# Q/K/V projections moved to split f32r matmuls, with a new prologue SBUF layout, in-place input norm and an earlier start of the expert-weight work

A Trainium2 kernel in raw Bass, reviewed for correctness before it was run.

## The reference

~~~python
import numpy as np
import jax
import jax.numpy as jnp
def _softmax(x, axis=-1):
    return jax.nn.softmax(x, axis=axis)
def _gelu(x):
    return jax.nn.gelu(x, approximate=True)
def _silu(x):
    return jax.nn.silu(x)
def _sigmoid(x):
    return jax.nn.sigmoid(x)
def _layernorm(x, axis=-1, eps=1e-05):
    m = jnp.mean(x, axis=axis, keepdims=True)
    v = jnp.var(x, axis=axis, keepdims=True)
    return (x - m) / jnp.sqrt(v + eps)
def _scatter_add(tgt, idx, src, axis=0):
    return tgt.at[idx].add(src)
def _segment_sum(src, seg, n):
    return jax.ops.segment_sum(src, seg, n)
kernel_name = 'mk_seq_preln_d1_jaxref_r8_dae108'
def setup_inputs(seed: int=0):
    np.random.seed(seed)
    _w = jnp.asarray
    def _L0_attn_setup():
        import jax, jax.numpy as jnp
        import numpy as np
        HIDDEN = 512
        HEADS = 32
        D_K = HIDDEN // HEADS
        key = jax.random.key(seed)
        ks = jax.random.split(key, 5)
        scale = 1.0 / np.sqrt(HIDDEN)
        x = jax.random.normal(ks[0], (2, 256, HIDDEN), dtype=jnp.float32)
        w_q = jax.random.uniform(ks[1], (HIDDEN, HIDDEN), jnp.float32, -scale, scale)
        w_k = jax.random.uniform(ks[2], (HIDDEN, HIDDEN), jnp.float32, -scale, scale)
        w_v = jax.random.uniform(ks[3], (HIDDEN, HIDDEN), jnp.float32, -scale, scale)
        w_o = jax.random.uniform(ks[4], (HIDDEN, HIDDEN), jnp.float32, -scale, scale)
        return {'x': x, 'w_q': w_q, 'w_k': w_k, 'w_v': w_v, 'w_o': w_o}
    _L0_attn_in = _L0_attn_setup()
    def _L0_ffn_setup():
        import jax, jax.numpy as jnp
        import numpy as np
        H, F, E, K = (512, 800, 8, 2)
        B, S = (1, 64)
        key = jax.random.key(seed)
        k0, k1, k2, k3, k4 = jax.random.split(key, 5)
        x = jax.random.normal(k0, (B, S, H), dtype=jnp.float32)
        gate_w = jax.random.normal(k1, (E, H), dtype=jnp.float32) * 0.02
        w1 = jax.random.normal(k2, (E, F, H), dtype=jnp.float32) * 0.02
        w3 = jax.random.normal(k3, (E, F, H), dtype=jnp.float32) * 0.02
        w2 = jax.random.normal(k4, (E, H, F), dtype=jnp.float32) * 0.02
        return {'x': x, 'gate_w': gate_w, 'w1': w1, 'w2': w2, 'w3': w3}
    _L0_ffn_in = _L0_ffn_setup()
    _d = {'L0_attn_x': _L0_attn_in['x'], 'L0_attn_w_q': _L0_attn_in['w_q'], 'L0_attn_w_k': _L0_attn_in['w_k'], 'L0_attn_w_v': _L0_attn_in['w_v'], 'L0_attn_w_o': _L0_attn_in['w_o'], 'L0_ffn_gate_w': _L0_ffn_in['gate_w'], 'L0_ffn_w1': _L0_ffn_in['w1'], 'L0_ffn_w2': _L0_ffn_in['w2'], 'L0_ffn_w3': _L0_ffn_in['w3']}
    _x0 = _d['L0_attn_x']
    _d['L0_attn_x'] = jax.random.normal(jax.random.fold_in(jax.random.key(seed), 1), (2, 512, 512), dtype=_x0.dtype)
    del _x0
    return _d
def reference(L0_attn_x, L0_attn_w_q, L0_attn_w_k, L0_attn_w_v, L0_attn_w_o, L0_ffn_gate_w, L0_ffn_w1, L0_ffn_w2, L0_ffn_w3):
    def _L0_attn_ref(x, w_q, w_k, w_v, w_o):
        import jax, jax.numpy as jnp
        import numpy as np
        HIDDEN = 512
        HEADS = 32
        D_K = HIDDEN // HEADS
        B, S, _ = x.shape
        def proj(w):
            y = jnp.einsum('bsd,ed->bse', x, w)
            return y.reshape(B, S, HEADS, D_K).transpose(0, 2, 1, 3)
        q, k, v = (proj(w_q), proj(w_k), proj(w_v))
        scores = jnp.einsum('bhqd,bhkd->bhqk', q, k) / jnp.sqrt(jnp.float32(D_K))
        attn = jax.nn.softmax(scores, axis=-1)
        out = jnp.einsum('bhqk,bhkd->bhqd', attn, v)
        out = out.transpose(0, 2, 1, 3).reshape(B, S, HIDDEN)
        return jnp.einsum('bse,oe->bso', out, w_o)
    def _L0_ffn_ref(x, gate_w, w1, w2, w3):
        import jax, jax.numpy as jnp
        import numpy as np
        H, F, E, K = (512, 800, 8, 2)
        B, S = (1, 64)
        b, s, h = x.shape
        xt = x.reshape(-1, h)
        T = xt.shape[0]
        logits = xt @ gate_w.T
        probs = jax.nn.softmax(logits, axis=-1)
        top_vals, top_idx = jax.lax.top_k(probs, K)
        top_vals = top_vals / jnp.sum(top_vals, axis=-1, keepdims=True)
        w_full = jnp.zeros((T, E), dtype=xt.dtype).at[jnp.arange(T)[:, None], top_idx].add(top_vals)
        h1 = jnp.einsum('th,efh->tef', xt, w1)
        h3 = jnp.einsum('th,efh->tef', xt, w3)
        act = jax.nn.silu(h1) * h3
        expert_out = jnp.einsum('tef,ehf->teh', act, w2)
        y = jnp.einsum('te,teh->th', w_full, expert_out)
        return y.reshape(b, s, h)
    x = L0_attn_x
    x = x + _L0_attn_ref(_layernorm(x, axis=-1), L0_attn_w_q, L0_attn_w_k, L0_attn_w_v, L0_attn_w_o)
    x = x + _L0_ffn_ref(_layernorm(x, axis=-1), L0_ffn_gate_w, L0_ffn_w1, L0_ffn_w2, L0_ffn_w3)
    return x
_drawn_inputs = setup_inputs
def setup_inputs(seed=0):
    import zlib
    import numpy as np
    out = dict(_drawn_inputs(seed))
    spreads = {}
    factors = {'L0_attn_w_q': 5.831,
     'L0_attn_w_k': 4.907,
     'L0_attn_w_v': 3.023,
     'L0_attn_w_o': 3.0,
     'L0_ffn_gate_w': 3.956,
     'L0_ffn_w1': 3.502,
     'L0_ffn_w2': 3.421,
     'L0_ffn_w3': 3.413}
    for name, (base, spread) in spreads.items():
        noise = np.random.default_rng([zlib.crc32(name.encode()), seed]).standard_normal(out[name].shape)
        drawn = base * np.exp(spread * noise) if base else spread * noise
        out[name] = jnp.asarray(drawn.astype(out[name].dtype))
    for name, factor in factors.items():
        out[name] = (out[name] * factor).astype(out[name].dtype)
    return out
~~~

## The kernel before

This version passed the check below.

Parts that the change does not touch are left out, as marked.

~~~python
import concourse.bass as bass
from concourse import mybir
from contextlib import ExitStack
P = 128
B, S, HID = 2, 512, 512
NH, D = 32, 16
T = B * S
NT = T // P
TPB = S // P
HC = HID // P
E, F, TOPK = 8, 800, 2
FH = F // 2
FC = -(-F // P)
FTAIL = F - (FC - 1) * P
GH = 4
NG = B * NH // GH
UNITS = 8
PROD = 3
ROWS = PROD * D
MROW = 64 + ROWS
RING = 3
MT = (T * TOPK - E) // P + E
EPS = 1e-5
def moe_layer(nc: bass.Bass, x, wq, wk, wv, wo, gw, w13, w2, w2t, out):
    f32, f32r, bf16 = mybir.dt.float32, mybir.dt.float32r, mybir.dt.bfloat16
    i32, u32 = mybir.dt.int32, mybir.dt.uint32
    ALU, ACT, AX = mybir.AluOpType, mybir.ActivationFunctionType, mybir.AxisListType
    xn2_dram = nc.dram_tensor("xn2_rows", [T, HID], f32, kind="Internal").ap()
    ctx = ExitStack()
    with ctx:
        def sem(name):
            return ctx.enter_context(nc.semaphore(name))
        def sb(c, name, shape, dt=f32):
            return c.enter_context(nc.sbuf_tensor(name, shape, dt))
# ... lines 35 to 47 left out
        dump_1 = sb(ctx, "dump_1", [P, 1])
        gw_sb = sb(ctx, "gw_sb", [P, HC, E])
        proj = ExitStack()
        q_hi = sb(proj, "q_hi", [P, NT, S], f32r)
        q_lo = sb(proj, "q_lo", [P, NT, S], f32r)
        k_hi = sb(proj, "k_hi", [P, NT, S], f32r)
        k_lo = sb(proj, "k_lo", [P, NT, S], f32r)
        o_all = q_hi[:, :, :].bitcast(f32)
        wo_sb = q_lo[:, 0:HC, :].bitcast(f32)
        att = ExitStack()
        q_shape, k_shape = [P, 2, 4, S], [P, 4, S]
        q0 = sb(att, "q_stack0", q_shape, f32r)
        k0 = sb(att, "k_stack0", k_shape, f32r)
        k1 = sb(att, "k_stack1", k_shape, f32r)
        v_ones = sb(att, "v_ones", [P, NT, NH, D, 2])
        sum_rec = sb(att, "sum_rec", [P, 2, GH * S // P])
        rec_row = sb(att, "rec_row", [P, S])
        pro = ExitStack()
        x_sb = sb(pro, "x_sb", [P, NT, HID])
        xn_sb = sb(pro, "xn_sb", [P, TPB, HID])
        xnT = sb(pro, "xnT", [P, HC, T])
        wq_sb = sb(pro, "wq_sb", [P, HC, HID])
        wk_sb = sb(pro, "wk_sb", [P, HC, HID])
        wv_sb = sb(pro, "wv_sb", [P, HC, HID])
        pro.close()
        q1 = sb(att, "q_stack1", q_shape, f32r)
        q2 = sb(att, "q_stack2", q_shape, f32r)
        k2 = sb(att, "k_stack2", k_shape, f32r)
        qs, ks = (q0, q1, q2), (k0, k1, k2)
        probs_t = sb(att, "probs_t", [P, 2, GH, S])
        o_raw = sb(att, "o_raw", [P, 2, S])
        rec_all = sb(att, "rec_all", [P, S])
        o_norm = sb(att, "o_norm", [P, 2, S])
        att.close()
        proj.close()
        w13_hi = sb(ctx, "w13_hi", [P, 4, HC, FH], f32r)
        w13_lo = sb(ctx, "w13_lo", [P, 4, HC, FH], f32r)
        w2_hi = sb(ctx, "w2_hi", [P, FC, HID], f32r)
        x1 = sb(ctx, "x1", [P, NT, HID])
# ... lines 87 to 137 left out
        new_f = sb(ctx, "new_f", [P, MT])
        new_i = sb(ctx, "new_i", [P, MT], i32)
        ps4 = ctx.enter_context(nc.psum_tensor("ps4", [P, 4, 512], f32))
        ps2 = ctx.enter_context(nc.psum_tensor("ps2", [P, 2, 512], f32))
        ps_o = ctx.enter_context(nc.psum_tensor("ps_o", [P, 512], f32))
        ps_m = ctx.enter_context(nc.psum_tensor("ps_m", [P, 512], f32))
        banks = [ps4[:, i, :] for i in range(4)] + [ps2[:, i, :] for i in range(2)] + [ps_o[:, :], ps_m[:, :]]
        NB = len(banks)
        s_x = [sem(f"s_x{b}") for b in range(B)]
        s_wq, s_wk, s_wv, s_wo, s_gw = (sem(n) for n in ("s_wq", "s_wk", "s_wv", "s_wo", "s_gw"))
        s_const = sem("s_const")
        s_dve = sem("s_dve")
        s_var, s_std = sem("s_var"), sem("s_std")
        s_xn = sem("s_xn")
        s_job = sem("s_job")
        s_ja = sem("s_ja")
        s_jd = sem("s_jd")
        s_stack = [sem(f"s_stack{r}") for r in range(RING)]
        s_row = [sem(f"s_row{r}") for r in range(4)]
# ... lines 157 to 189 left out
        N_CONST = 10
        jobs = []
        for b in range(B):
            jobs += [("t", b, i) for i in range(TPB)]
            jobs += [(kind, b, i) for kind in "qk" for i in range(HC)]
            jobs += [("v", b, i) for i in range(TPB)]
        n_of = {j: n for n, j in enumerate(jobs)}
        a_count = [n + 1 for n in range(len(jobs))]
        d_count, c = [], 0
        for j in jobs:
            c += j[0] in "qk"
            d_count.append(c)
        def job_read(eng, n):
            if jobs[n][0] in "qk":
                eng.wait_ge(s_jd, d_count[n])
            eng.wait_ge(s_ja, a_count[n])
        def head_at(g, j):
            at = (g // 2) % RING
            return qs[at][:, j % 2, 2 * (g % 2) + j // 2, :], ks[at][:, 2 * (g % 2) + j // 2, :]
        def scores_at(u2):
            j, qt = divmod(u2, TPB)
            return j, qt, (j % 2) * 8 + (j // 2) * TPB + qt
        turns = []
# ... lines 213 to 226 left out
                if what in ("maxima", "projection", "router"):
                    eng.wait_ge({"maxima": s_mr, "projection": s_res, "router": s_t2e}[what], before + 1)
                else:
                    eng.wait_ge(s_mx, before * 16 + what + 1)
        block = ctx.enter_context(nc.Block())
        @block.sync
        def _(sp):
            x_t = x.rearrange("(n p) h -> p n h", p=P)
            sp.dma_start(x_sb[:, 0:TPB, :], x_t[:, 0:TPB, :]).then_inc(s_x[0], 16)
            sp.dma_start(wq_sb[:, :, :], wq.rearrange("p (c e) -> p c e", c=HC)).then_inc(s_wq, 16)
            sp.dma_start(wk_sb[:, :, :], wk.rearrange("p (c e) -> p c e", c=HC)).then_inc(s_wk, 16)
            sp.dma_start(x_sb[:, TPB:NT, :], x_t[:, TPB:NT, :]).then_inc(s_x[1], 16)
            sp.dma_start(wv_sb[:, :, :], wv.rearrange("p (c e) -> p c e", c=HC)).then_inc(s_wv, 16)
            sp.wait_ge(s_zero, 3)
            sp.dma_start(out[T:T + P, :], rec_row[:, :]).then_inc(s_init, 16)
            for s in range(-4, NG + 2):
                g = s + 1
                if 0 <= g < NG:
                    sp.wait_ge(s_mr, g + 1)
                    for par in range(2):
                        sp.dma_start(qs[(g // 2) % RING][MROW:MROW + 1, par, 2 * (g % 2):2 * (g % 2) + 2, :].bitcast(f32)
                                     .rearrange("a p (t c) -> a (p t) c", c=P),
# ... lines 249 to 262 left out
                if pair < NG // 2:
                    at = pair % RING
                    if s % 2 == 0:
                        sp.wait_ge(s_ones, 2 * min(pair + 1, RING))
                        if pair >= RING:
                            sp.wait_ge(s_st, UNITS * (2 * (pair - RING) + 2))
                        last = ("k", pair // HC, pair % HC)
                        sp.wait_ge(s_jd, d_count[n_of[last]])
                    par = s % 2
                    for part, (qsrc, ksrc) in enumerate(((q_hi, k_hi), (q_lo, k_hi), (q_hi, k_lo))):
                        dst = slice(64 * par + D * part, 64 * par + D * (part + 1))
                        for to, frm in ((qs[at][dst, par, :, :], qsrc), (ks[at][dst, :, :], ksrc)):
                            sp.dma_start(to.bitcast(f32),
                                         frm[64 * par:64 * par + 64, pair, :].bitcast(f32)).then_inc(s_stack[at], 16)
                g = s - 2
                if g >= 0:
# ... lines 279 to 281 left out
                if g == 8:
                    sp.dma_start(wo_sb, wo.rearrange("p (c e) -> p c e", c=HC)).then_inc(s_wo, 16)
                    sp.dma_start(gw_sb[:, :, :], gw.rearrange("p (c e) -> p c e", c=HC)).then_inc(s_gw, 16)
                if s in (NG - 2, NG - 1):
                    b = s - (NG - 2)
                    sp.wait_ge(s_st, UNITS * (NG - 2))
                    sp.dma_start(x1[:, b * TPB:(b + 1) * TPB, :], x_t[:, b * TPB:(b + 1) * TPB, :]).then_inc(s_x[b], 16)
            sp.wait_ge(s_pv, TPB * NG)
            sp.wait_ge(s_on, NG)
# ... lines 291 to 298 left out
            def load2(e, cond):
                sp.dma_start(w2_sb[:, 0:FC - 1, :].rearrange("p c f -> p (c f)"),
                             w2[bass.ds(e, 1), :, :].rearrange("a p n -> (a p) n"), cond=cond).then_inc(s_w2, 16)
                sp.dma_start(w2_sb[0:FTAIL, FC - 1, :],
                             w2t[bass.ds(e, 1), :, :].rearrange("a p n -> (a p) n"), cond=cond).then_inc(s_w2, 16)
# ... lines 304 to 319 left out
            for b in range(B):
                sp.wait_ge(s_xn2, TPB * (b + 1))
                sp.dma_start(xn2_dram.rearrange("(n p) h -> p n h", p=P)[:, b * TPB:(b + 1) * TPB, :],
                             xn2[:, b * TPB:(b + 1) * TPB, :]).then_inc(s_rows, 16)
            sp.dma_start(out[0:T, :].rearrange("(n p) h -> p n h", p=P), x1[:, :, :]).then_inc(s_init, 16)
            sp.wait_ge(s_slot, 1)
            e, new = of_tile(0)
            for q in range(4):
# ... lines 328 to 341 left out
        def _(pool):
            pool.memset(ident[:, :], 0.0).then_inc(s_zero, 1)
            pool.memset(before_b[:, :], 1.0).then_inc(s_zero, 1)
            pool.memset(rec_row[:, :], 0.0).then_inc(s_zero, 1)
# ... lines 346 to 360 left out
            pool.iota(row_i[:, :], pattern=[[1, P]], base=0, channel_multiplier=0).then_inc(s_const, 1)
            pool.iota(token_1[:, :], pattern=[[P, NT]], base=1, channel_multiplier=1,
                      allow_small_or_imprecise_dtypes=True).then_inc(s_const, 1)
            pool.iota(dump_1[:, :], pattern=[[0, 1]], base=T + 1, channel_multiplier=1,
                      allow_small_or_imprecise_dtypes=True).then_inc(s_const, 1)
            pool.memset(e_before[:, :, :], 1.0).then_inc(s_zt, 1)
            pool.wait_ge(s_zt, 1)
            pool.affine_select(out=e_before[:, :, :], in_=e_before[:, :, :], compare_op=ALU.is_gt, fill=0.0,
                               base=0, pattern=[[1, E], [-1, E]], channel_multiplier=0).then_inc(s_const, 1)
            pool.wait_ge(s_job, n_of[("t", 1, TPB - 1)] + 1)
            prepare(1)
            pool.wait_ge(s_job, len(jobs))
            prepare(2)
            for g in range(NG):
                pool.wait_ge(s_sh, g + 1)
                if g >= 2:
                    pool.wait_ge(s_oc[g % 2], 16 * (g // 2))
                pool.tensor_tensor(o_norm[:, g % 2, :], o_raw[:, g % 2, :], rec_all[:, :],
                                   ALU.mult).then_inc(s_on, 1)
            pool.wait_ge(s_pv, TPB * NG)
            pool.memset(w2_sb[:, FC - 1, :], 0.0).then_inc(s_tail, 1)
# ... lines 382 to 385 left out
            def number(now, rows, i):
                return pool.tensor_copy(now[:, :], rows[:, bass.ds(i, 1)]).then_inc(s_now, 1)
            def rows_in():
                pool.indirect_dma_start(
                    out=xg[:, :], out_offset=None, in_=xn2_dram[:, :],
                    in_offset=bass.IndirectOffsetOnAxis(ap=from_now[:, 0:1], axis=0)).then_inc(s_xg, 16)
            def add_rows():
                pool.indirect_dma_start(
                    out=out[:, :], out_offset=bass.IndirectOffsetOnAxis(ap=to_now[:, 0:1], axis=0),
                    in_=y_sb[:, :], in_offset=None, compute_op=ALU.add).then_inc(s_add, 16)
            def split2(c0, c1):
                return pool.tensor_tensor(w2_lo[:, c0:c1, :], w2_sb[:, c0:c1, :], w2_hi[:, c0:c1, :].bitcast(f32),
                                          ALU.subtract)
            def split13(i):
                pool.wait_ge(s_hi13, 4 * i + 4)
                c = HC - 1
                pool.tensor_tensor(w13_lo[:, 3, c, :], w13_sb[:, 3, c, :], w13_hi[:, 3, c, :].bitcast(f32),
                                   ALU.subtract).then_inc(s_lo13p, 1)
            pool.wait_ge(s_where, 1)
            pool.wait_ge(s_rows, 16 * B)
            for i in range(3):
# ... lines 407 to 435 left out
                pool.wait_ge(s_ye, i)
                if i < MT:
                    pool.wait_ge(s_hi2, 2 * i + 2)
                    split2(FC // 2, FC).then_inc(s_lo2[1], 1)
                add_rows()
                pool.wait_ge(s_add, 16 * i)
        @block.tensor
        def _(pe):
            pe.wait_ge(s_const, N_CONST)
            for n, (kind, b, i) in enumerate(jobs):
                if n >= NB:
                    job_read(pe, n - NB)
                o = banks[n % NB]
                if kind == "t":
                    pe.wait_ge(s_xn, b * TPB + i + 1)
                    for c in range(HC):
                        last = pe.transpose(o[:, c * P:(c + 1) * P], xn_sb[:, i, c * P:(c + 1) * P], ident[:, :])
                elif kind in "qk":
                    w = wq_sb if kind == "q" else wk_sb
                    pe.wait_ge(s_wq if kind == "q" else s_wk, 16)
                    pe.wait_ge(s_ja, a_count[n_of[("t", b, TPB - 1)]])
                    for c in range(HC):
                        last = pe.matmul(o, w[:, c, i * P:(i + 1) * P], xnT[:, c, b * S:(b + 1) * S],
                                         start=(c == 0), stop=(c == HC - 1))
                else:
                    pe.wait_ge(s_wv, 16)
                    t0 = b * S + i * P
                    for c in range(HC):
                        last = pe.matmul(o, xnT[:, c, t0:t0 + P], wv_sb[:, c, :],
                                         start=(c == 0), stop=(c == HC - 1))
                last.then_inc(s_job, 1)
            for n in range(len(jobs) - NB, len(jobs)):
                job_read(pe, n)
            def pv(g, kc):
                if not 0 <= g < NG:
                    return
                pe.wait_ge(s_ex, UNITS * g + 2 * (kc + 1))
                if kc == 0 and g >= 1:
                    pe.wait_ge(s_or, g)
                for j in range(GH):
                    last = pe.matmul(ps_o[32 * j:32 * j + 32, :],
                                     v_ones[:, (g // 8) * TPB + kc, (g % 8) * GH + j, :, :].rearrange("p d o -> p (d o)"),
                                     probs_t[:, kc % 2, j, :], start=(kc == 0), stop=(kc == TPB - 1),
                                     tile_position=(0, 32 * j))
                last.then_inc(s_pv, 1)
            def max_t(g):
                pe.wait_ge(s_mx, 16 * (g + 1))
                max_bank_free(pe, g, "maxima")
                pe.transpose(max_bank(g, "maxima")[0:4 * GH, 0:P], neg_max[:, g % 2, :], ident[:, :]).then_inc(s_mt, 1)
            def key_max(g, u2):
                if g >= NG:
# ... lines 487 to 492 left out
            def scores(g, u):
# ... lines 494 to 499 left out
                for c in range(2):
                    q, k = head_at(g, 2 * half + c)
                    last = pe.matmul(ps4[:, 2 * (n % 2) + c, :], k[0:MROW + 1, kc * P:(kc + 1) * P],
                                     q[0:MROW + 1, :], start=True, stop=True)
                last.then_inc(s_st, 1)
            def project(o, t, c0, c1):
                b, qt = divmod(t, TPB)
# ... lines 507 to 513 left out
            def projection(t):
                pe.wait_ge(s_wo, 16)
                packed(NG // B)
                max_bank_free(pe, t, "projection")
# ... lines 518 to 546 left out
            for t in range(TPB, NT):
                project(ps4[:, t % TPB, :], t, HC - 1, HC).then_inc(s_op, 1)
            pe.wait_ge(s_gw, 16)
            pe.wait_ge(s_or, NG)
            for b in range(B):
                tiles = range(b * TPB, (b + 1) * TPB)
                for t in tiles:
                    pe.wait_ge(s_xn2, t + 1)
                    max_bank_free(pe, t, "router")
                    o = max_bank(t, "router")
                    for c in range(HC):
                        last = pe.transpose(o[:, c * P:(c + 1) * P], xn2[:, t, c * P:(c + 1) * P], ident[:, :])
                    last.then_inc(s_t2, 1)
                for t in tiles:
                    pe.wait_ge(s_t2e, t + 1)
                    for c in range(HC):
                        last = pe.matmul(ps_o[:, t * E:(t + 1) * E], xn2T[:, t % TPB, c, :], gw_sb[:, c, :],
                                         start=(c == 0), stop=(c == HC - 1))
                    last.then_inc(s_lg, 1)
            pe.wait_ge(s_pick, 1)
            pk = picks[:, :, :].rearrange("p t e -> p (t e)")
# ... lines 568 to 571 left out
            for t in range(NT):
                last = pe.matmul(ps2[:, 0, 0:E], ones_b[:, :], pk[:, t * E:(t + 1) * E],
                                 start=(t == 0), stop=(t == NT - 1))
            last.then_inc(s_rank, 1)
            for k in range(TOPK):
                pe.wait_ge(s_hot, k + 1)
                for t in range(NT):
                    last = pe.matmul(ps4[:, 0, 0:2 * MT], row_hot[:, k, t, :],
                                     of_slot[:, k, t, :, :].rearrange("p a m -> p (a m)"),
                                     start=(k == 0 and t == 0), stop=(k == TOPK - 1 and t == NT - 1))
            last.then_inc(s_inv, 1)
            def rows_in(i):
                pe.wait_ge(s_xg, 16 * (i + 1))
                for c in range(HC):
                    last = pe.transpose(ps_m[:, c * P:(c + 1) * P], xg[:, c * P:(c + 1) * P], ident[:, :])
                last.then_inc(s_xt, 1)
            def three(o, x_hi, x_lo, w_hi, w_lo, start, stop):
                pe.matmul(o, x_hi, w_hi, start=start, stop=False)
                pe.matmul(o, x_hi, w_lo, start=False, stop=False)
                return pe.matmul(o, x_lo, w_hi, start=False, stop=stop)
            def up(i):
                pe.wait_ge(s_xl, i + 1)
                for q in range(4):
                    pe.wait_ge(s_lo13, 4 * i + q + 1)
                    if q == 3:
                        pe.wait_ge(s_lo13p, i + 1)
                    if not (isinstance(i, int) and i == 0) and q in (0, 2):
                        pe.wait_ge((s_silu, s_act)[q // 2], i)
                    for c in range(HC):
                        last = three(ps4[:, q, 0:FH], xgT_hi[:, c, :], xgT_lo[:, c, :], w13_hi[:, q, c, :],
                                     w13_lo[:, q, c, :], c == 0, c == HC - 1)
                    last.then_inc(s_up, 1)
            def down(i):
                pe.wait_ge(s_al, i + 1)
                if not (isinstance(i, int) and i == 0):
                    pe.wait_ge(s_ye, i)
                for c in range(FC):
# ... lines 609 to 613 left out
                    if c in (FC // 2 - 1, FC - 1):
                        last.then_inc(s_down, 1)
            def inner_t(i):
                pe.wait_ge(s_act, i + 1)
                for c in range(FC):
                    k = P if c < FC - 1 else FTAIL
                    last = pe.transpose(ps2[0:k, c // 4, (c % 4) * P:(c % 4 + 1) * P],
                                        act[:, c * P:c * P + k], ident[:, :])
                last.then_inc(s_at, 1)
            rows_in(0)
            up(0)
# ... lines 625 to 631 left out
            up(MT - 1)
            down(MT - 2)
            inner_t(MT - 1)
            down(MT - 1)
        @block.scalar
        def _(a):
            def root(n, t0):
                a.wait_ge(s_var, n)
                a.activation(rstd[:, t0:t0 + TPB], rstd[:, t0:t0 + TPB], ACT.Sqrt).then_inc(s_std, 1)
            for b in range(B):
                root(b + 1, b * TPB)
            for n, (kind, b, i) in enumerate(jobs):
                o = banks[n % NB]
                a.wait_ge(s_job, n + 1)
                if kind == "t":
                    t0 = b * S + i * P
                    a.activation(xnT[:, :, t0:t0 + P], o.rearrange("p (c t) -> p c t", c=HC), ACT.Copy).then_inc(s_ja, 1)
                elif kind == "v":
                    a.activation(v_ones[:, b * TPB + i, :, :, 0], o.rearrange("p (h d) -> p h d", d=D),
                                 ACT.Copy).then_inc(s_ja, 1)
                else:
                    hi = q_hi if kind == "q" else k_hi
                    a.activation(hi[:, b * HC + i, :], o, ACT.Copy).then_inc(s_ja, 1)
            for s in range(-2, NG + 1):
                for u in range(UNITS):
                    g = s + 1
                    if u == 0 and 0 <= g < NG:
# ... lines 659 to 661 left out
                        a.activation(max_rows[:, g % 2, :], max_bank(g, "maxima")[0:4 * GH, 0:P],
                                     ACT.Copy).then_inc(s_mr, 1)
                    g = s - 1
                    if u == 2 and g >= 0:
                        a.wait_ge(s_pv, TPB * (g + 1))
                        if g >= 2:
                            a.wait_ge(s_so[g % 2], 16 * (g // 2))
                            a.wait_ge(s_on, g - 1)
                        a.activation(o_raw[:, g % 2, :], ps_o[:, :], ACT.Copy).then_inc(s_or, 1)
                    if 0 <= s < NG:
                        n = s * UNITS + u
# ... lines 673 to 679 left out
            for t in range(NT):
# ... lines 681 to 685 left out
                a.activation(xn2T[:, t % TPB, :, :], max_bank(t, "router").rearrange("p (c t) -> p c t", c=HC),
                             ACT.Copy).then_inc(s_t2e, 1)
            a.wait_ge(s_lsh, 1)
            a.activation(pe_[:, :, :], lsh[:, :, :], ACT.Exp).then_inc(s_lex, 1)
            def split13(i, q):
                a.wait_ge(s_w13[q], 16 * (i + 2))
                if not (isinstance(i, int) and i == 0):
                    a.wait_ge(s_up, 4 * i + q - 3)
                a.activation(w13_hi[:, q, :, :], w13_sb[:, q, :, :], ACT.Copy).then_inc(s_hi13, 1)
            def split2(i, h):
                a.wait_ge(s_w2, 32 * (i + 2))
                if not (isinstance(i, int) and i == 0):
                    a.wait_ge(s_down, 2 * i + h - 1)
                c = slice(FC // 2, FC) if h else slice(0, FC // 2)
                a.activation(w2_hi[:, c, :], w2_sb[:, c, :], ACT.Copy).then_inc(s_hi2, 1)
            def silu(i):
                a.wait_ge(s_up, 4 * i + 2)
# ... lines 703 to 706 left out
            def rows_hi(i):
                a.wait_ge(s_xt, i + 1)
                if not (isinstance(i, int) and i == 0):
                    a.wait_ge(s_up, 4 * i)
                a.activation(xgT_hi[:, :, :].rearrange("p c t -> p (c t)"), ps_m[:, :], ACT.Copy).then_inc(s_xh, 1)
            def inner_hi(i):
                a.wait_ge(s_at, i + 1)
# ... lines 714 to 716 left out
                a.activation(actT_hi[:, 4:6, :].rearrange("p c t -> p (c t)"), ps2[:, 1, 0:2 * P], ACT.Copy)
                a.activation(actT_hi[0:FTAIL, FC - 1, :], ps2[0:FTAIL, 1, 2 * P:3 * P], ACT.Copy).then_inc(s_ah, 1)
            def y_out(i):
                a.wait_ge(s_down, 2 * i + 2)
                if not (isinstance(i, int) and i == 0):
                    a.wait_ge(s_add, 16 * i)
                a.activation(y_sb[:, :], ps_o[:, :], ACT.Copy, scale=inv[:, 1, bass.ds(i, 1)]).then_inc(s_ye, 1)
            for q in range(4):
                split13(0, q)
# ... lines 726 to 750 left out
            inner_hi(MT - 1)
            y_out(MT - 1)
        @block.vector
        def _(v):
            chain, norms = [0], [0]
            def link(ins):
                chain[0] += 1
                ins.then_inc(s_dve, 1)
                v.wait_ge(s_dve, chain[0])
            def norm(src, dst, t0, n, done, free):
                for t in range(t0, t0 + n):
                    ins = v.bn_stats(stats[:, t, :], src[:, t, :])
                link(ins)
                for t in range(t0, t0 + n):
                    ins = v.bn_aggr(aggr[:, t, :], stats[:, t, :])
                link(ins)
                v.tensor_scalar(rstd[:, t0:t0 + n], aggr[:, t0:t0 + n, 1], EPS, None, ALU.add).then_inc(s_var, 1)
                norms[0] += 1
                v.wait_ge(s_std, norms[0])
                link(v.reciprocal(rstd[:, t0:t0 + n], rstd[:, t0:t0 + n]))
                if free is not None:
                    v.wait_ge(s_job, free)
                for k in range(n):
                    t = t0 + k
                    v.tensor_scalar(dst(t), src[:, t, :], aggr[:, t, 0:1], rstd[:, t:t + 1],
                                    ALU.subtract, ALU.mult).then_inc(done, 1)
            for b in range(B):
                v.wait_ge(s_x[b], 16)
                norm(x_sb, lambda t: xn_sb[:, t % TPB, :], b * TPB, TPB, s_xn, n_of[("t", 0, TPB - 1)] + 1 if b else None)
            for n, (kind, b, i) in enumerate(jobs):
                if kind in "qk":
                    hi, lo = (q_hi, q_lo) if kind == "q" else (k_hi, k_lo)
                    v.wait_ge(s_ja, a_count[n])
                    v.tensor_tensor(lo[:, b * HC + i, :], banks[n % NB], hi[:, b * HC + i, :].bitcast(f32),
                                    ALU.subtract).then_inc(s_jd, 1)
            def residual(t):
                v.wait_ge(s_x[t // TPB], 32)
                v.wait_ge(s_op, t + 1)
                o = max_bank(t, "projection") if t < TPB else ps4[:, t % TPB, :]
                v.tensor_tensor(x1[:, t, :], o, x1[:, t, :], ALU.add).then_inc(s_res, 1)
            for s in range(-2, NG + 2):
                ga = s + 2
# ... lines 793 to 808 left out
                        v.wait_ge(s_rb, 16 * (g + 1))
                        if g >= 1:
                            v.wait_ge(s_on, g)
                        v.stream_shuffle(rec_all[:, :], rec_row[:, :], [1] * 32).then_inc(s_sh, 1)
            for b in range(B):
                for t in range(b * TPB, (b + 1) * TPB):
                    if t >= 2:
                        residual(t)
                v.wait_ge(s_res, (b + 1) * TPB)
                norm(x1, lambda t: xn2[:, t, :], b * TPB, TPB, s_xn2, None)
            v.wait_ge(s_lg, NT)
            v.wait_ge(s_const, N_CONST)
            lg = ps_o[:, 0:NT * E].rearrange("p (t e) -> p t e", e=E)
            wide = lambda a: a.unsqueeze(2).broadcast_to([P, NT, E])
            link(v.tensor_reduce(lmax[:, :], lg, AX.X, ALU.max))
            v.tensor_tensor(lsh[:, :, :], lg, wide(lmax[:, :]), ALU.subtract).then_inc(s_lsh, 1)
            v.wait_ge(s_lex, 1)
            link(v.tensor_reduce(psums[:, :], pe_[:, :, :], AX.X, ALU.add))
            link(v.reciprocal(prec[:, :], psums[:, :]))
# ... lines 828 to 839 left out
            link(ins)
            v.tensor_tensor(picks[:, :, :], pick[:, 0, :, :], pick[:, 1, :, :], ALU.add).then_inc(s_pick, 1)
            for k in range(TOPK):
                v.tensor_tensor(wtok[:, k, :], top[:, :, k], wrec[:, :], ALU.mult)
# ... lines 844 to 850 left out
            v.scalar_tensor_tensor(slot_e[:, :, :], first[:, :].unsqueeze(1).broadcast_to([P, NT, E]), float(P),
                                   ps_m[:, 0:NT * E].rearrange("p (t e) -> p t e", e=E), ALU.mult, ALU.add)
            link(v.tensor_tensor(ends[:, :], first[:, :], c_f[:, :], ALU.add))
            for k in range(TOPK):
                v.tensor_tensor(slot_p[:, k, :, :], pick[:, k, :, :], slot_e[:, :, :], ALU.mult)
            link(v.tensor_tensor(passed[:, :, :], ends[:, :].unsqueeze(1).broadcast_to([P, MT, E]),
                                 tile_of[:, :, :], ALU.is_le))
            v.tensor_reduce(slot_f[:, :, :], slot_p[:, :, :, :], AX.X, ALU.add)
            link(v.tensor_reduce(tile_f[:, :], passed[:, :, :], AX.X, ALU.add))
            link(v.tensor_copy(slot_i[:, :, :], slot_f[:, :, :]))
            v.tensor_scalar(slot_row[:, :, :], slot_i[:, :, :], P - 1, None, ALU.bitwise_and)
            link(v.tensor_scalar(slot_tile[:, :, :], slot_i[:, :, :], 7, None, ALU.arith_shift_right))
            tiles = tile_of[:, :, 0].unsqueeze(1).broadcast_to([P, NT, MT])
            for k in range(TOPK):
                ins = v.tensor_tensor(tile_hot[:, k, :, :], tiles, slot_tile[:, k, :].unsqueeze(2).broadcast_to([P, NT, MT]),
                                      ALU.is_equal)
            link(ins)
            for k in range(TOPK):
                v.tensor_tensor(of_slot[:, k, :, 0, :], tile_hot[:, k, :, :],
                                token_1[:, :].unsqueeze(2).broadcast_to([P, NT, MT]), ALU.mult)
                v.tensor_tensor(of_slot[:, k, :, 1, :], tile_hot[:, k, :, :],
                                wtok[:, k, :].unsqueeze(2).broadcast_to([P, NT, MT]), ALU.mult)
                v.tensor_tensor(row_hot[:, k, :, :], row_i[:, :].unsqueeze(1).broadcast_to([P, NT, P]),
                                slot_row[:, k, :].unsqueeze(2).broadcast_to([P, NT, P]), ALU.is_equal).then_inc(s_hot, 1)
            link(v.tensor_scalar(tile_f[:, :], tile_f[:, :], float(E - 1), None, ALU.min))
            v.tensor_copy(tile_i[:, :], tile_f[:, :])
            v.tensor_copy(new_f[:, 0:1], tile_f[:, 0:1])
            link(v.tensor_tensor(new_f[:, 1:MT], tile_f[:, 1:MT], tile_f[:, 0:MT - 1], ALU.subtract))
            v.tensor_scalar(new_i[:, :], new_f[:, :], 0.0, None, ALU.is_gt).then_inc(s_slot, 1)
            v.wait_ge(s_inv, 1)
            link(v.tensor_copy(inv[:, :, :].rearrange("p a m -> p (a m)"), ps4[:, 0, 0:2 * MT]))
            v.tensor_scalar(from_row[:, :], inv[:, 0, :], -1.0, 0.0, ALU.add, ALU.max)
            link(v.tensor_scalar(empty[:, :], inv[:, 0, :], 0.0, dump_1[:, 0:1], ALU.is_equal, ALU.mult))
            v.scalar_tensor_tensor(to_row[:, :], inv[:, 0, :], -1.0, empty[:, :], ALU.add, ALU.add).then_inc(s_where, 1)
            def split13(i, q):
                v.wait_ge(s_hi13, 4 * i + q + 1)
                if not (isinstance(i, int) and i == 0):
                    v.wait_ge(s_up, 4 * i + q - 3)
                c = slice(0, HC - (q == 3))
                v.tensor_tensor(w13_lo[:, q, c, :], w13_sb[:, q, c, :], w13_hi[:, q, c, :].bitcast(f32),
                                ALU.subtract).then_inc(s_lo13, 1)
            def split2(i):
                v.wait_ge(s_hi2, 2 * i + 1)
                if not (isinstance(i, int) and i == 0):
                    v.wait_ge(s_down, 2 * i - 1)
                v.tensor_tensor(w2_lo[:, 0:FC // 2, :], w2_sb[:, 0:FC // 2, :], w2_hi[:, 0:FC // 2, :].bitcast(f32),
                                ALU.subtract).then_inc(s_lo2[0], 1)
            def rows_lo(i):
                v.wait_ge(s_xh, i + 1)
                if not (isinstance(i, int) and i == 0):
                    v.wait_ge(s_up, 4 * i)
                v.tensor_tensor(xgT_lo[:, :, :].rearrange("p c t -> p (c t)"), ps_m[:, :],
                                xgT_hi[:, :, :].rearrange("p c t -> p (c t)").bitcast(f32), ALU.subtract).then_inc(s_xl, 1)
            def gated(i):
                v.wait_ge(s_silu, i + 1)
# ... lines 906 to 908 left out
                v.tensor_tensor(act[:, :].rearrange("p (h f) -> p h f", h=2), gate[:, :].rearrange("p (h f) -> p h f", h=2),
                                ps4[:, 2:4, 0:FH], ALU.mult).then_inc(s_act, 1)
            def inner_lo(i):
                v.wait_ge(s_ah, i + 1)
                if not (isinstance(i, int) and i == 0):
                    v.wait_ge(s_down, 2 * i)
                for k, c0, c1, bank in ((P, 0, 4, 0), (P, 4, 6, 1), (FTAIL, 6, 7, 1)):
                    at = (c0 % 4) * P
                    last = v.tensor_tensor(actT_lo[0:k, c0:c1, :].rearrange("p c t -> p (c t)"),
                                           ps2[0:k, bank, at:at + (c1 - c0) * P],
                                           actT_hi[0:k, c0:c1, :].rearrange("p c t -> p (c t)").bitcast(f32), ALU.subtract)
                last.then_inc(s_al, 1)
            for q in range(4):
                split13(0, q)
            rows_lo(0)
            def step(i, more=True):
                if more:
                    for q in range(3):
                        split13(i + 1, q)
                gated(i)
                if more:
                    rows_lo(i + 1)
                    split13(i + 1, 3)
                split2(i)
                inner_lo(i)
# ... lines 934 to 937 left out
def kernel(L0_attn_x, L0_attn_w_q, L0_attn_w_k, L0_attn_w_v, L0_attn_w_o,
# ... lines 939 to 966 left out
    args = [nc.dram_tensor(k, a.shape, mybir.dt.from_np(a.dtype), kind="ExternalInput").ap() for k, a in arrays.items()]
    args.append(nc.dram_tensor("out", (T + P, HID), mybir.dt.float32, kind="ExternalOutput").ap())
# ... lines 969 to 972 left out
~~~

## The change

The Q, K and V projections stop using full fp32 matmuls. Activations and weights are split into f32r high and low parts, and three f32r products are accumulated per chunk, as the expert layers already do. Raw weights are staged in halves of the Q/K buffers that are not yet in use, x is normalised in place, and the transposed activations are kept for one batch at a time so that everything fits. In the router tail, the tile-to-expert numbers are published earlier so that the first expert's weight load and split overlap the slot computation.

~~~diff
--- before.py
+++ after.py
@@ -53,28 +53,30 @@
         k_hi = sb(proj, "k_hi", [P, NT, S], f32r)
         k_lo = sb(proj, "k_lo", [P, NT, S], f32r)
         o_all = q_hi[:, :, :].bitcast(f32)
         wo_sb = q_lo[:, 0:HC, :].bitcast(f32)
+        w_raw = [t[:, HC:2 * HC, :].bitcast(f32) for t in (q_lo, k_lo, k_hi)]
         att = ExitStack()
         q_shape, k_shape = [P, 2, 4, S], [P, 4, S]
         q0 = sb(att, "q_stack0", q_shape, f32r)
         k0 = sb(att, "k_stack0", k_shape, f32r)
-        k1 = sb(att, "k_stack1", k_shape, f32r)
         v_ones = sb(att, "v_ones", [P, NT, NH, D, 2])
         sum_rec = sb(att, "sum_rec", [P, 2, GH * S // P])
         rec_row = sb(att, "rec_row", [P, S])
         pro = ExitStack()
-        x_sb = sb(pro, "x_sb", [P, NT, HID])
-        xn_sb = sb(pro, "xn_sb", [P, TPB, HID])
-        xnT = sb(pro, "xnT", [P, HC, T])
-        wq_sb = sb(pro, "wq_sb", [P, HC, HID])
-        wk_sb = sb(pro, "wk_sb", [P, HC, HID])
-        wv_sb = sb(pro, "wv_sb", [P, HC, HID])
+        w_hi = [sb(pro, f"w{n}_hi", [P, HC, HID], f32r) for n in "qkv"]
+        w_lo = [sb(pro, f"w{n}_lo", [P, HC, HID], f32r) for n in "qkv"]
         pro.close()
         q1 = sb(att, "q_stack1", q_shape, f32r)
+        k1 = sb(att, "k_stack1", k_shape, f32r)
         q2 = sb(att, "q_stack2", q_shape, f32r)
         k2 = sb(att, "k_stack2", k_shape, f32r)
         qs, ks = (q0, q1, q2), (k0, k1, k2)
+        pro = ExitStack()
+        x_sb = sb(pro, "x_sb", [P, NT, HID])
+        xnT_hi = sb(pro, "xnT_hi", [P, HC, S], f32r)
+        xnT_lo = sb(pro, "xnT_lo", [P, HC, S], f32r)
+        pro.close()
         probs_t = sb(att, "probs_t", [P, 2, GH, S])
         o_raw = sb(att, "o_raw", [P, 2, S])
         rec_all = sb(att, "rec_all", [P, S])
         o_norm = sb(att, "o_norm", [P, 2, S])
@@ -143,9 +145,11 @@
         ps_m = ctx.enter_context(nc.psum_tensor("ps_m", [P, 512], f32))
         banks = [ps4[:, i, :] for i in range(4)] + [ps2[:, i, :] for i in range(2)] + [ps_o[:, :], ps_m[:, :]]
         NB = len(banks)
         s_x = [sem(f"s_x{b}") for b in range(B)]
-        s_wq, s_wk, s_wv, s_wo, s_gw = (sem(n) for n in ("s_wq", "s_wk", "s_wv", "s_wo", "s_gw"))
+        s_w = [sem(f"s_w{n}") for n in "qkv"]
+        s_wh, s_wl = sem("s_wh"), sem("s_wl")
+        s_wo, s_gw = sem("s_wo"), sem("s_gw")
         s_const = sem("s_const")
         s_dve = sem("s_dve")
         s_var, s_std = sem("s_var"), sem("s_std")
         s_xn = sem("s_xn")
@@ -196,12 +200,12 @@
         n_of = {j: n for n, j in enumerate(jobs)}
         a_count = [n + 1 for n in range(len(jobs))]
         d_count, c = [], 0
         for j in jobs:
-            c += j[0] in "qk"
+            c += j[0] in "tqk"
             d_count.append(c)
         def job_read(eng, n):
-            if jobs[n][0] in "qk":
+            if jobs[n][0] in "tqk":
                 eng.wait_ge(s_jd, d_count[n])
             eng.wait_ge(s_ja, a_count[n])
         def head_at(g, j):
             at = (g // 2) % RING
@@ -232,12 +236,11 @@
         @block.sync
         def _(sp):
             x_t = x.rearrange("(n p) h -> p n h", p=P)
             sp.dma_start(x_sb[:, 0:TPB, :], x_t[:, 0:TPB, :]).then_inc(s_x[0], 16)
-            sp.dma_start(wq_sb[:, :, :], wq.rearrange("p (c e) -> p c e", c=HC)).then_inc(s_wq, 16)
-            sp.dma_start(wk_sb[:, :, :], wk.rearrange("p (c e) -> p c e", c=HC)).then_inc(s_wk, 16)
+            for to, w, done in zip(w_raw, (wq, wk, wv), s_w):
+                sp.dma_start(to, w.rearrange("p (c e) -> p c e", c=HC)).then_inc(done, 16)
             sp.dma_start(x_sb[:, TPB:NT, :], x_t[:, TPB:NT, :]).then_inc(s_x[1], 16)
-            sp.dma_start(wv_sb[:, :, :], wv.rearrange("p (c e) -> p c e", c=HC)).then_inc(s_wv, 16)
             sp.wait_ge(s_zero, 3)
             sp.dma_start(out[T:T + P, :], rec_row[:, :]).then_inc(s_init, 16)
             for s in range(-4, NG + 2):
                 g = s + 1
@@ -366,11 +369,10 @@
             pool.memset(e_before[:, :, :], 1.0).then_inc(s_zt, 1)
             pool.wait_ge(s_zt, 1)
             pool.affine_select(out=e_before[:, :, :], in_=e_before[:, :, :], compare_op=ALU.is_gt, fill=0.0,
                                base=0, pattern=[[1, E], [-1, E]], channel_multiplier=0).then_inc(s_const, 1)
-            pool.wait_ge(s_job, n_of[("t", 1, TPB - 1)] + 1)
+            pool.wait_ge(s_job, len(jobs))
             prepare(1)
-            pool.wait_ge(s_job, len(jobs))
             prepare(2)
             for g in range(NG):
                 pool.wait_ge(s_sh, g + 1)
                 if g >= 2:
@@ -441,29 +443,32 @@
                 pool.wait_ge(s_add, 16 * i)
         @block.tensor
         def _(pe):
             pe.wait_ge(s_const, N_CONST)
+            def three(o, x_hi, x_lo, w_hi, w_lo, start, stop):
+                pe.matmul(o, x_hi, w_hi, start=start, stop=False)
+                pe.matmul(o, x_hi, w_lo, start=False, stop=False)
+                return pe.matmul(o, x_lo, w_hi, start=False, stop=stop)
             for n, (kind, b, i) in enumerate(jobs):
                 if n >= NB:
                     job_read(pe, n - NB)
                 o = banks[n % NB]
                 if kind == "t":
                     pe.wait_ge(s_xn, b * TPB + i + 1)
                     for c in range(HC):
-                        last = pe.transpose(o[:, c * P:(c + 1) * P], xn_sb[:, i, c * P:(c + 1) * P], ident[:, :])
-                elif kind in "qk":
-                    w = wq_sb if kind == "q" else wk_sb
-                    pe.wait_ge(s_wq if kind == "q" else s_wk, 16)
-                    pe.wait_ge(s_ja, a_count[n_of[("t", b, TPB - 1)]])
+                        last = pe.transpose(o[:, c * P:(c + 1) * P], x_sb[:, b * TPB + i, c * P:(c + 1) * P], ident[:, :])
+                else:
+                    which = "qkv".index(kind)
+                    pe.wait_ge(s_wl, which + 1)
+                    pe.wait_ge(s_jd, d_count[n_of[("t", b, TPB - 1)]])
+                    at = slice(i * P, (i + 1) * P)
                     for c in range(HC):
-                        last = pe.matmul(o, w[:, c, i * P:(i + 1) * P], xnT[:, c, b * S:(b + 1) * S],
-                                         start=(c == 0), stop=(c == HC - 1))
-                else:
-                    pe.wait_ge(s_wv, 16)
-                    t0 = b * S + i * P
-                    for c in range(HC):
-                        last = pe.matmul(o, xnT[:, c, t0:t0 + P], wv_sb[:, c, :],
-                                         start=(c == 0), stop=(c == HC - 1))
+                        x2 = [t[:, c, :] for t in (xnT_hi, xnT_lo)]
+                        w2 = [t[which][:, c, :] for t in (w_hi, w_lo)]
+                        if kind == "v":
+                            last = three(o, *(t[:, at] for t in x2), *w2, c == 0, c == HC - 1)
+                        else:
+                            last = three(o, *(t[:, at] for t in w2), *x2, c == 0, c == HC - 1)
                 last.then_inc(s_job, 1)
             for n in range(len(jobs) - NB, len(jobs)):
                 job_read(pe, n)
             def pv(g, kc):
@@ -584,12 +589,8 @@
                 pe.wait_ge(s_xg, 16 * (i + 1))
                 for c in range(HC):
                     last = pe.transpose(ps_m[:, c * P:(c + 1) * P], xg[:, c * P:(c + 1) * P], ident[:, :])
                 last.then_inc(s_xt, 1)
-            def three(o, x_hi, x_lo, w_hi, w_lo, start, stop):
-                pe.matmul(o, x_hi, w_hi, start=start, stop=False)
-                pe.matmul(o, x_hi, w_lo, start=False, stop=False)
-                return pe.matmul(o, x_lo, w_hi, start=False, stop=stop)
             def up(i):
                 pe.wait_ge(s_xl, i + 1)
                 for q in range(4):
                     pe.wait_ge(s_lo13, 4 * i + q + 1)
@@ -637,16 +638,23 @@
         def _(a):
             def root(n, t0):
                 a.wait_ge(s_var, n)
                 a.activation(rstd[:, t0:t0 + TPB], rstd[:, t0:t0 + TPB], ACT.Sqrt).then_inc(s_std, 1)
-            for b in range(B):
-                root(b + 1, b * TPB)
+            def weights(which):
+                a.wait_ge(s_w[which], 16)
+                a.activation(w_hi[which][:, :, :], w_raw[which], ACT.Copy).then_inc(s_wh, 1)
+            root(1, 0)
+            weights(0)
             for n, (kind, b, i) in enumerate(jobs):
                 o = banks[n % NB]
+                if (kind, b, i) == ("q", 0, 0):
+                    weights(1)
+                    weights(2)
+                    root(2, TPB)
                 a.wait_ge(s_job, n + 1)
                 if kind == "t":
-                    t0 = b * S + i * P
-                    a.activation(xnT[:, :, t0:t0 + P], o.rearrange("p (c t) -> p c t", c=HC), ACT.Copy).then_inc(s_ja, 1)
+                    a.activation(xnT_hi[:, :, i * P:(i + 1) * P], o.rearrange("p (c t) -> p c t", c=HC),
+                                 ACT.Copy).then_inc(s_ja, 1)
                 elif kind == "v":
                     a.activation(v_ones[:, b * TPB + i, :, :, 0], o.rearrange("p (h d) -> p h d", d=D),
                                  ACT.Copy).then_inc(s_ja, 1)
                 else:
@@ -756,9 +764,9 @@
             def link(ins):
                 chain[0] += 1
                 ins.then_inc(s_dve, 1)
                 v.wait_ge(s_dve, chain[0])
-            def norm(src, dst, t0, n, done, free):
+            def norm(src, dst, t0, n, done):
                 for t in range(t0, t0 + n):
                     ins = v.bn_stats(stats[:, t, :], src[:, t, :])
                 link(ins)
                 for t in range(t0, t0 + n):
@@ -767,19 +775,32 @@
                 v.tensor_scalar(rstd[:, t0:t0 + n], aggr[:, t0:t0 + n, 1], EPS, None, ALU.add).then_inc(s_var, 1)
                 norms[0] += 1
                 v.wait_ge(s_std, norms[0])
                 link(v.reciprocal(rstd[:, t0:t0 + n], rstd[:, t0:t0 + n]))
-                if free is not None:
-                    v.wait_ge(s_job, free)
                 for k in range(n):
                     t = t0 + k
                     v.tensor_scalar(dst(t), src[:, t, :], aggr[:, t, 0:1], rstd[:, t:t + 1],
                                     ALU.subtract, ALU.mult).then_inc(done, 1)
-            for b in range(B):
+            def weights(which):
+                v.wait_ge(s_wh, which + 1)
+                v.tensor_tensor(w_lo[which][:, :, :], w_raw[which], w_hi[which][:, :, :].bitcast(f32),
+                                ALU.subtract).then_inc(s_wl, 1)
+            def norm_x(b):
                 v.wait_ge(s_x[b], 16)
-                norm(x_sb, lambda t: xn_sb[:, t % TPB, :], b * TPB, TPB, s_xn, n_of[("t", 0, TPB - 1)] + 1 if b else None)
+                norm(x_sb, lambda t: x_sb[:, t, :], b * TPB, TPB, s_xn)
+            norm_x(0)
+            weights(0)
             for n, (kind, b, i) in enumerate(jobs):
-                if kind in "qk":
+                if (kind, b, i) == ("q", 0, 0):
+                    weights(1)
+                    weights(2)
+                    norm_x(1)
+                if kind == "t":
+                    v.wait_ge(s_ja, a_count[n])
+                    at = slice(i * P, (i + 1) * P)
+                    v.tensor_tensor(xnT_lo[:, :, at], banks[n % NB].rearrange("p (c t) -> p c t", c=HC),
+                                    xnT_hi[:, :, at].bitcast(f32), ALU.subtract).then_inc(s_jd, 1)
+                elif kind in "qk":
                     hi, lo = (q_hi, q_lo) if kind == "q" else (k_hi, k_lo)
                     v.wait_ge(s_ja, a_count[n])
                     v.tensor_tensor(lo[:, b * HC + i, :], banks[n % NB], hi[:, b * HC + i, :].bitcast(f32),
                                     ALU.subtract).then_inc(s_jd, 1)
@@ -814,9 +835,9 @@
                 for t in range(b * TPB, (b + 1) * TPB):
                     if t >= 2:
                         residual(t)
                 v.wait_ge(s_res, (b + 1) * TPB)
-                norm(x1, lambda t: xn2[:, t, :], b * TPB, TPB, s_xn2, None)
+                norm(x1, lambda t: xn2[:, t, :], b * TPB, TPB, s_xn2)
             v.wait_ge(s_lg, NT)
             v.wait_ge(s_const, N_CONST)
             lg = ps_o[:, 0:NT * E].rearrange("p (t e) -> p t e", e=E)
             wide = lambda a: a.unsqueeze(2).broadcast_to([P, NT, E])
@@ -856,8 +877,13 @@
             link(v.tensor_tensor(passed[:, :, :], ends[:, :].unsqueeze(1).broadcast_to([P, MT, E]),
                                  tile_of[:, :, :], ALU.is_le))
             v.tensor_reduce(slot_f[:, :, :], slot_p[:, :, :, :], AX.X, ALU.add)
             link(v.tensor_reduce(tile_f[:, :], passed[:, :, :], AX.X, ALU.add))
+            link(v.tensor_scalar(tile_f[:, :], tile_f[:, :], float(E - 1), None, ALU.min))
+            v.tensor_copy(tile_i[:, :], tile_f[:, :])
+            v.tensor_copy(new_f[:, 0:1], tile_f[:, 0:1])
+            link(v.tensor_tensor(new_f[:, 1:MT], tile_f[:, 1:MT], tile_f[:, 0:MT - 1], ALU.subtract))
+            v.tensor_scalar(new_i[:, :], new_f[:, :], 0.0, None, ALU.is_gt).then_inc(s_slot, 1)
             link(v.tensor_copy(slot_i[:, :, :], slot_f[:, :, :]))
             v.tensor_scalar(slot_row[:, :, :], slot_i[:, :, :], P - 1, None, ALU.bitwise_and)
             link(v.tensor_scalar(slot_tile[:, :, :], slot_i[:, :, :], 7, None, ALU.arith_shift_right))
             tiles = tile_of[:, :, 0].unsqueeze(1).broadcast_to([P, NT, MT])
@@ -871,25 +897,21 @@
                 v.tensor_tensor(of_slot[:, k, :, 1, :], tile_hot[:, k, :, :],
                                 wtok[:, k, :].unsqueeze(2).broadcast_to([P, NT, MT]), ALU.mult)
                 v.tensor_tensor(row_hot[:, k, :, :], row_i[:, :].unsqueeze(1).broadcast_to([P, NT, P]),
                                 slot_row[:, k, :].unsqueeze(2).broadcast_to([P, NT, P]), ALU.is_equal).then_inc(s_hot, 1)
-            link(v.tensor_scalar(tile_f[:, :], tile_f[:, :], float(E - 1), None, ALU.min))
-            v.tensor_copy(tile_i[:, :], tile_f[:, :])
-            v.tensor_copy(new_f[:, 0:1], tile_f[:, 0:1])
-            link(v.tensor_tensor(new_f[:, 1:MT], tile_f[:, 1:MT], tile_f[:, 0:MT - 1], ALU.subtract))
-            v.tensor_scalar(new_i[:, :], new_f[:, :], 0.0, None, ALU.is_gt).then_inc(s_slot, 1)
+            def split13(i, q):
+                v.wait_ge(s_hi13, 4 * i + q + 1)
+                if not (isinstance(i, int) and i == 0):
+                    v.wait_ge(s_up, 4 * i + q - 3)
+                c = slice(0, HC - (q == 3))
+                v.tensor_tensor(w13_lo[:, q, c, :], w13_sb[:, q, c, :], w13_hi[:, q, c, :].bitcast(f32),
+                                ALU.subtract).then_inc(s_lo13, 1)
+            split13(0, 0)
             v.wait_ge(s_inv, 1)
             link(v.tensor_copy(inv[:, :, :].rearrange("p a m -> p (a m)"), ps4[:, 0, 0:2 * MT]))
             v.tensor_scalar(from_row[:, :], inv[:, 0, :], -1.0, 0.0, ALU.add, ALU.max)
             link(v.tensor_scalar(empty[:, :], inv[:, 0, :], 0.0, dump_1[:, 0:1], ALU.is_equal, ALU.mult))
             v.scalar_tensor_tensor(to_row[:, :], inv[:, 0, :], -1.0, empty[:, :], ALU.add, ALU.add).then_inc(s_where, 1)
-            def split13(i, q):
-                v.wait_ge(s_hi13, 4 * i + q + 1)
-                if not (isinstance(i, int) and i == 0):
-                    v.wait_ge(s_up, 4 * i + q - 3)
-                c = slice(0, HC - (q == 3))
-                v.tensor_tensor(w13_lo[:, q, c, :], w13_sb[:, q, c, :], w13_hi[:, q, c, :].bitcast(f32),
-                                ALU.subtract).then_inc(s_lo13, 1)
             def split2(i):
                 v.wait_ge(s_hi2, 2 * i + 1)
                 if not (isinstance(i, int) and i == 0):
                     v.wait_ge(s_down, 2 * i - 1)
@@ -917,11 +939,12 @@
                     last = v.tensor_tensor(actT_lo[0:k, c0:c1, :].rearrange("p c t -> p (c t)"),
                                            ps2[0:k, bank, at:at + (c1 - c0) * P],
                                            actT_hi[0:k, c0:c1, :].rearrange("p c t -> p (c t)").bitcast(f32), ALU.subtract)
                 last.then_inc(s_al, 1)
-            for q in range(4):
+            for q in (1, 2):
                 split13(0, q)
             rows_lo(0)
+            split13(0, 3)
             def step(i, more=True):
                 if more:
                     for q in range(3):
                         split13(i + 1, q)
~~~

## The check

The check is the build for the chip, then a run in the instruction-level simulator with its race detector on. The run must end, and the outputs must be finite and agree with the reference within bounds. The ways it can end:

A. it passes
B. a data race: two accesses to the same memory (SBUF, PSUM or DRAM) that nothing orders, a PSUM bank conflict among them
C. a semaphore race: a wait that different increments can meet, or an increment or clear that is not ordered with a wait and can change what the wait sees
D. deadlock or hang: instructions wait on each other for ever, whether the build finds the cycle, the simulator stops, or the run times out
E. NaN or inf turns up in an output or on the way
F. wrong values: finite, but they differ from the reference by more than the check allows
G. a read of memory that was never written or still holds another tile's data, or an access out of bounds
H. the build refuses the kernel: no space, an operand or instruction that the hardware rules do not allow, or a check of the builder such as low-precision accumulation
I. the chip stops the program with an error

## The review, before the run

**SBUF overlays.**
- `w_hi` and `w_lo` take 6 × 8 = 48 KiB. `q1`, `k1`, `q2`, `k2` then take 16+8+16+8 = 48 KiB over exactly that range.
- `prepare(1)` and `prepare(2)` now both follow `pool.wait_ge(s_job, len(jobs))`. The last matmul that reads the splits is therefore done. The ACT and DVE accesses precede it through `s_wh`, `s_wl` and PE.
- `x_sb`, `xnT_hi`, `xnT_lo` (32 KiB) lie under `probs_t`, `o_raw`, `rec_all`, `o_norm` (26 KiB). All four are first written downstream of attention scores or PV, after every projection job.
- Moving `k1` shifts `v_ones`, `sum_rec`, `rec_row` and `q1` down by 8 KiB. `q2`, `k2`, `probs_t` and the buffers after them keep their old addresses. `x1` still covers `q0`, guarded by `s_st >= UNITS * (NG - 2)`. Visible expert-phase writes follow the end of attention.

**Raw weights in `q_lo`, `k_lo`, `k_hi`, second halves.**
- They are overwritten only by batch 1 results. ACT writes `k_hi[:, 4:]` after `s_job` of a batch 1 K job. PE had already passed `s_wl >= 3` for the batch 0 V jobs, so DVE has finished reading raw V.
- The DVE writes to `q_lo` and `k_lo` follow its own reads and the ACT reads through the same chain. Batch 0 uses only the first halves.

**`xnT` reused across batches.** ACT writes batch 1 at n=16 after `s_job >= 17`, which covers V jobs 12..15. DVE writes `xnT_lo` after `s_ja >= 17`. PE waits for `s_jd` of the batch's last transpose, which transitively covers the ACT write.

**Counts.** `d_count` now includes "t" and DVE increments `s_jd` for t, q and k in that order: 12 for batch 0, 16 after the batch 1 transposes. `job_read` and the SP stacking wait use the same table. Each of the eight PSUM banks is released by both ACT and DVE; DVE reads after `s_ja`, so the two never read a bank together. `s_xn` reaches 8.

**Deadlock in the prologue.** ACT runs root 1, weights 0, jobs 0..3, weights 1 and 2, root 2. DVE runs norm 0, weights 0, jobs 0..3, weights 1 and 2, norm 1. Root 2 needs `s_var = 2`, which DVE reaches after `s_wh = 3`, and ACT has already supplied that. PE job 4 needs `s_wl >= 1` and `s_jd >= 4`. SP blocking on `s_ones` for pair 1 cannot stall the jobs, because their five loads are issued first.

**In-place norm.** Source and destination patterns are identical and the statistics are linked before use. The residual reloads x from DRAM into `x1`, so losing raw x is harmless.

**Router tail.** `tile_f` is linked before the min, and `tile_i` and `new_i` precede `s_slot`. `split13(0, 0)` before `s_inv` needs only ACT's split of a load released by `s_slot`. `rows_lo(0)` before `split13(0, 3)` matches the order in `step`. It would lock only if ACT's hidden order before `rows_hi(0)` waited on a load behind `s_lo13 >= 4`. That is unlikely.

**Shapes and numerics.** Q/K use weights [128,128] stationary against x [128,512]; V swaps them. Start and stop flags cover all 12 products. The dropped lo·lo term is tiny beside the expected router gaps. Local `w2` shadows the DRAM argument only inside the PE function, where the visible code does not use that argument.

**Least trusted place: capacity.** The attention peak is 64 + 58.1 + 48 + 32 ≈ 202.1 KiB plus the permanent small tensors, up from about 196 KiB. The SBUF page of the Trainium skill gives about 208 KiB usable. The constants look like about 4.6 KiB, partly hidden, so the total is about 206.7 KiB. It is tight but fits.

Chances: A 85, B 4, C 1, D 2, E 1, F 2, G 1, H 4, I 0.
Forecast: A

## The result

The version passed the check.

## Why

The check passed. No earlier try and no run with a part left out is shown, so the reasons come from the code; each slip named here is not run.

**The new overlay is released late enough.** `q1`, `k1`, `q2`, `k2` (16+8+16+8 KiB) now lie on `w_hi` and `w_lo` (6 × 8 KiB). By this layout `q1` lies on the high parts of Wq and Wk, and `k1` on the high part of Wv. Batch 1's projection jobs still read them, up to job 31. `pool.wait_ge(s_job, len(jobs))` before `prepare(1)` holds the refill until all 32 jobs are done. The old wait, `n_of[("t", 1, TPB - 1)] + 1`, is 20. Had it stayed, the refill could have run beside the matmuls of jobs 20 to 31, a data race.

**Raw weights are read before batch 1 overwrites them.** They sit in slices 4 to 7 of `q_lo`, `k_lo` and `k_hi`. Batch 0 uses only slices 0 to 3. The first batch 1 write into raw Wv is ACT's `a.activation(hi[:, b * HC + i, :], o, ACT.Copy)` for a K job. Before that job, the tensor engine passed `pe.wait_ge(s_wl, which + 1)` with value 3 for batch 0's V jobs, so the vector engine had finished with Wv. The K jobs themselves wait for `s_wl` 2 and not 3.

**One `xnT` pair serves both batches.** ACT writes batch 1's first part after `s_job >= 17`. The tensor engine has then finished batch 0's V jobs, numbers 12 to 15. The vector engine follows through `s_ja >= 17`.

**Counts agree.** The vector engine now adds to `s_jd` for t, q and k. `c += j[0] in "tqk"` changes the table, `if jobs[n][0] in "tqk":` changes the bank release, and the stacking wait in the sync stream uses the same table. The last transposes give 4 and 16. With "qk" left in the table, the projection's wait would have been 0 for batch 0, and `xnT_lo` could have been read before it was written.

**The engines' orders match.** ACT and the vector engine both put weights 1 and 2 and the second norm before job 4. Root 2 needs `s_var` 2, which the vector engine gives after `s_wh` 3, and ACT has given that already.

**In-place norm.** `link(ins)` after the statistics orders their reads before the write to `x_sb`. The residual uses a fresh load of x into `x1`.

**Numerics.** Each output accumulates 4 chunks × 3 products under one start and one stop. Of the four split products only low·low is dropped.

**Router tail.** `tile_f` is complete and linked before the clip. Nothing visible between the old and the new place reads the unclipped value.

The evidence does not settle the margins: neither the error nor the free SBUF is printed. The hidden ACT order before `rows_hi(0)` and the expert-phase buffers are settled only by the pass.

## On a chip

The pass leaves open whether f32r products round on a chip as the simulator rounds them, since nothing shown says so. The in-place fp32 `tensor_scalar` on `x_sb` is also not run on a chip: the VectorE page of the Trainium skill measures wrong results for copies whose source and destination partly overlap, while here the two ranges are identical, a case it gives no measurement for.

## The review in hindsight

The forecast was right. The deciding step was the lifetime check of each new overlay against its actual releasing wait: the splits under `q1` to `k2`, released by `s_job` at 32, and the raw weights, released through `s_wl >= 3`. Following ACT and the vector engine through the prologue in code order closed the deadlock question for the prologue.

One sentence on the counts is loose: "Each of the eight PSUM banks is released by both ACT and DVE". In this ring a V job is read by ACT alone, and `job_read` adds the `s_jd` wait only for t, q and k. The conclusion stands, because the wait set matches the readers of each kind.

Two closures rested on likelihood: "The constants look like about 4.6 KiB" and "That is unlikely" about the hidden ACT order. Both concern lines left out. The pass shows that the kernel fits and does not lock, not that the 4.6 KiB is right. The sum that the review calls the attention peak is the prologue's: its last 32 KiB are `x_sb`, `xnT_hi` and `xnT_lo`, where attention needs 26 KiB. The expert phase could not be summed from what is printed.

## What to carry to other kernels

When buffers move to a new overlay, find the last reader and writer of the old contents again and recompute the wait that releases the range; here the right value went from 20 jobs to 32. When a semaphore gains a new kind of increment, check every place that uses its count table, including waits in other engines' streams. When work is inserted into two engines that feed each other, write out both orders and follow the waits once in code order.
